# A change to a kernel

A Trainium2 kernel in raw Bass. Each change is traced through the code before it is run; then its result is given, and at the end why.

## The inputs

From the reference program:

~~~python
kernel_name = 'mk_xattn_ffn_d2_seqx_r8_073a68'
~~~

The reference program's inputs, by name, type and shape:

~~~text
x: float32 [16, 128, 128]
ctx_1024: float32 [16, 128, 128]
L0_xattn_Wq: float32 [128, 128]
L0_xattn_bq: float32 [128]
L0_xattn_Wk: float32 [128, 128]
L0_xattn_bk: float32 [128]
L0_xattn_Wv: float32 [128, 128]
L0_xattn_bv: float32 [128]
L0_xattn_Wo: float32 [128, 128]
L0_xattn_bo: float32 [128]
L0_ffn_Wr: float32 [8, 128]
L0_ffn_W1: float32 [8, 128, 512]
L0_ffn_W2: float32 [8, 512, 128]
L1_xattn_Wq: float32 [128, 128]
L1_xattn_bq: float32 [128]
L1_xattn_Wk: float32 [128, 128]
L1_xattn_bk: float32 [128]
L1_xattn_Wv: float32 [128, 128]
L1_xattn_bv: float32 [128]
L1_xattn_Wo: float32 [128, 128]
L1_xattn_bo: float32 [128]
L1_ffn_Wqkv: float32 [6, 128, 3072]
L1_ffn_q_scale: float32 [6, 64]
L1_ffn_k_scale: float32 [6, 64]
L1_ffn_Wo: float32 [6, 1024, 128]
L1_ffn_ln_g: float32 [6, 128]
L1_ffn_ln_b: float32 [6, 128]
L1_ffn_W1: float32 [6, 128, 682]
L1_ffn_b1: float32 [6, 682]
L1_ffn_W2: float32 [6, 341, 128]
L1_ffn_b2: float32 [6, 128]
~~~

## The kernel

This version passes the check below. Parts that the changes do not touch are left out, as marked.

~~~python
from contextlib import ExitStack
import numpy as np
import concourse.bass as bass
from concourse import mybir
F32 = mybir.dt.float32
BF16 = mybir.dt.bfloat16
I32 = mybir.dt.int32
U32 = mybir.dt.uint32
ALU = mybir.AluOpType
ACT = mybir.ActivationFunctionType
AX = mybir.AxisListType
P = 128
B = 16
D = 128
HEADS = 16
UH = HEADS // 2
UNITS = 2 * B
BANK = 512
LN_EPS = 1e-5
FLT_MAX = float(np.finfo(np.float32).max)
DEPTH0 = D // HEADS
SCALE0 = float(DEPTH0) ** -0.5
EXPERTS = 8
FF = 512
TOPK = 2
ROWS = B * P * TOPK
CHUNK = ROWS // EXPERTS
SCALE1 = float(D) ** -0.5
LAYERS = 6
DH = 64
INNER = HEADS * DH
WINDOW = 32
GLU = 341
GCH = [(0, 128), (128, 128), (256, GLU - 256)]
QK_SCALE = 8.0
QUAD = 4
QUADS = B // QUAD
def units(eng, body, ahead):
    for i in range(4):
        body(i // 2, i, i, lambda k: i >= k)
    with eng.Fori(2, B - 3, 2) as b0:
        for s in range(4):
            body(b0 + s // 2, b0 * 2 + s, s, lambda k: True)
    for i in range(UNITS - 4, UNITS + ahead):
        body(i // 2, i, i % 4, lambda k: i - k < UNITS)
def one(b):
    return bass.ds(b, 1)
def row(ap):
    return ap.rearrange("p o d -> p (o d)")
class Core:
    def __init__(self, nc, ctx, io):
        self.nc, self.io = nc, io
        self.sems = ctx
        sb = lambda name, shape, dt=F32: ctx.enter_context(nc.sbuf_tensor(name, shape, dt))
        self.X = sb("X", [P, B, D])
        self.ident = sb("ident", [P, P])
        self.stats = sb("ln_stats", [P, B, 6])
        self.meanvar = sb("ln_meanvar", [P, B, 2])
        self.vareps = sb("ln_vareps", [P, B])
        self.rstd = sb("ln_rstd", [P, B])
        self.minus_half = sb("minus_half", [P, B])
    def sem(self, name):
        return self.sems.enter_context(self.nc.semaphore(name))
def ln_stats_dve(dve, c, stats_done, ln_step, X):
    for b in range(B):
        dve.bn_stats(c.stats[:, b, :], X[:, b, :]).then_inc(stats_done, 1)
    dve.wait_ge(stats_done, B)
    for b in range(B):
        dve.bn_aggr(c.meanvar[:, b, :], c.stats[:, b, :]).then_inc(stats_done, 1)
    dve.wait_ge(stats_done, 2 * B)
    dve.tensor_scalar(c.vareps[:, :], c.meanvar[:, :, 1], LN_EPS, None, ALU.add).then_inc(ln_step, 1)
def ln_rstd_pool(pool, c, ln_step, rstd_done):
    pool.memset(c.minus_half[:, :], -0.5).then_inc(rstd_done, 1)
    pool.wait_ge(rstd_done, 1)
    pool.wait_ge(ln_step, 1)
    pool.tensor_tensor(c.rstd[:, :], c.vareps[:, :], c.minus_half[:, :], ALU.pow).then_inc(rstd_done, 1)
def first_attention(c):
    nc, io = c.nc, c.io
    with ExitStack() as ctx:
        sb = lambda name, shape, dt=F32: ctx.enter_context(nc.sbuf_tensor("a_" + name, shape, dt))
        ps = lambda name, shape, dt=F32: ctx.enter_context(nc.psum_tensor("a_" + name, shape, dt))
        sem = lambda name: c.sem("a_" + name)
        X = c.X
        w_raw = sb("w_raw", [P, 2, D])
        w_pad = sb("w_pad", [P, 2, 4, P])
        b_pad = sb("b_pad", [P, 2, 2, 2])
        bv_all = sb("bv_all", [P, D])
        bo_all = sb("bo_all", [P, D])
        ctx_in = sb("ctx_in", [P, 2, D])
# ... lines 90 to 110 stand in the diff
        xn_ready, t_done, xcT_ready = sem("xn_ready"), sem("t_done"), sem("xcT_ready")
# ... lines 112 to 117 stand in the diff
        @block.sync
        def _(sp):
            sp.dma_start(X[:, :, :], io["x"].rearrange("b t d -> t b d")).then_inc(ld_x, 16)
            sp.dma_start(c.ident[:, :], io["c_ident"]).then_inc(ld_w, 16)
            sp.dma_start(w_pad[:, :, :, :], io["l_w0_pad"]).then_inc(ld_w, 16)
            sp.dma_start(b_pad[:, :, :, :], io["l_b0_pad"]).then_inc(ld_w, 16)
            for n, w in enumerate(("Wv", "Wo")):
                sp.dma_start(w_raw[:, n, :], io["L0_xattn_" + w]).then_inc(ld_w, 16)
            for b in range(2):
                sp.dma_start(ctx_in[:, b, :], io["ctx_1024"][b]).then_inc(ld_ctx[b], 16)
            sp.dma_start(bv_all[:, :], io["L0_xattn_bv"].partition_broadcast(P)).then_inc(ld_w, 16)
            sp.dma_start(bo_all[:, :], io["L0_xattn_bo"].partition_broadcast(P)).then_inc(ld_w, 16)
            with sp.Fori(0, B - 3, 2) as b0:
                for p in range(2):
                    sp.wait_ge(t_done, b0 + p + 1)
                    sp.dma_start(ctx_in[:, p, :], io["ctx_1024"][bass.ds(b0 + p + 2, 1), :, :]
# ... lines 134 to 140 stand in the diff
            dve.wait_ge(ld_x, 16)
            ln_stats_dve(dve, c, stats_done, ln_step, X)
            dve.wait_ge(ld_w, 16 * 7)
            dve.wait_ge(rstd_done, 2)
            def stage(b, pb):
# ... lines 146 to 152 stand in the diff
                    dve.wait_ge(qk_proj, i + 1)
                    dve.tensor_tensor(qkT[:, u, :, :], psP[:, :, :],
                                      b_pad[:, u, :, :].rearrange("p a g -> p (a g)").unsqueeze(2)
                                      .to_broadcast([P, 4, P]), ALU.add).then_inc(qk_ready, 1)
# ... lines 157 to 169 stand in the diff
                    dve.tensor_reduce(mx[:, v, :].rearrange("p (h g) -> p h g", h=4), psS[:, :, 0:2, :],
                                      AX.X, ALU.max).then_inc(mx_done, 1)
                    dve.wait_ge(mx_done, i)
                    dve.tensor_tensor(sd[:, v, :, :].rearrange("p (h g) k -> p h g k", h=4), psS[:, :, 0:2, :],
                                      mx[:, v, :].rearrange("p (h g) -> p h g", h=4).unsqueeze(3)
                                      .to_broadcast([P, 4, 2, P]), ALU.subtract).then_inc(sd_done, 1)
                if live(4) and u == 0:
                    dve.wait_ge(wo_done, b - 1)
                    dve.tensor_tensor(proj[:, :], psT[:, 3, :], bo_all[:, :], ALU.add).then_inc(proj_done, 1)
# ... lines 179 to 194 stand in the diff
        def _(act):
            def evac_xc(b, pb):
                act.wait_ge(t_done, b + 1)
                act.activation(xcT[:, pb, :, :], psT[:, 0:2, :], ACT.Copy)\
                   .then_inc(xcT_ready, 1)
            evac_xc(0, 0)
            def body(b, i, s, live):
                u, pb = s % 2, s // 2
                if live(4) and u == 0:
                    act.wait_ge(onT_done, b - 1)
                    act.activation(onT[:, :], psT[:, 2, :], ACT.Copy).then_inc(onT_ready, 1)
                if live(2):
                    for part, bank in enumerate((psPT, psP)):
                        act.wait_ge(pt_done, i * 2 - 3 + part)
                        act.activation(prT[:, 4 * part:4 * part + 4, :], bank[:, :, :], ACT.Copy)\
# ... lines 210 to 215 stand in the diff
                       .then_inc(exp_done, 1)
            units(act, body, 3)
        @block.tensor
        def _(pe):
            pe.wait_ge(ld_w, 16 * 7)
            def transposes(b, pb):
                pe.wait_ge(xn_ready, b + 1)
                pe.wait_ge(ld_ctx[pb], b * 8 + 16 - 8 * pb)
                pe.transpose(psT[:, 0, :], xn_in[:, pb, :], c.ident[:, :])
                pe.transpose(psT[:, 1, :], ctx_in[:, pb, :], c.ident[:, :]).then_inc(t_done, 1)
            transposes(0, 0)
            def body(b, i, s, live):
                u, pb = s % 2, s // 2
                if live(0):
                    pe.wait_ge(xcT_ready, b + 1)
                    if live(1):
                        pe.wait_ge(qk_ready, i)
                    if live(3):
                        pe.wait_ge(pt_ready, i * 2 - 4)
                    for qk in range(2):
                        for g in range(2):
                            mm = pe.matmul(psP[:, 2 * qk + g, :], w_pad[:, qk, 2 * u + g, :],
                                           xcT[:, pb, qk, :], start=True, stop=True)
# ... lines 239 to 252 stand in the diff
                    if live(2):
                        pe.wait_ge(sd_done, i - 1)
                    for g in range(2):
                        for blk in range(4):
                            r = slice(32 * blk, 32 * blk + 32)
# ... lines 258 to 263 stand in the diff
                        if part == 1 and live(0):
                            pe.wait_ge(qk_ready, i + 1)
                        for n in range(4):
                            mm = pe.transpose(bank[:, n, :], pr[:, u, 4 * part + n, :], c.ident[:, :])
                        mm.then_inc(pt_done, 1)
                if live(4) and u == 0:
                    pe.wait_ge(onT_ready, b - 1)
                    pe.matmul(psT[:, 3, :], onT[:, :], w_raw[:, 1, :], start=True, stop=True).then_inc(wo_done, 1)
                if live(0) and u == 1 and live(-1):
                    if live(4):
                        pe.wait_ge(proj_done, b - 1)
                    transposes(b + 1, 1 - pb)
                if live(2):
                    q = ((s - 2) % 4) // 2
                    if live(0) and u == 0:
                        pe.wait_ge(v_ready, b + 1)
                    if live(3):
# ... lines 281 to 291 stand in the diff
    nc, io = c.nc, c.io
    with ExitStack() as ctx:
        sb = lambda name, shape, dt=F32: ctx.enter_context(nc.sbuf_tensor("b_" + name, shape, dt))
        ps = lambda name, shape, dt=F32: ctx.enter_context(nc.psum_tensor("b_" + name, shape, dt))
        sem = lambda name: c.sem("b_" + name)
        X, E, T4 = c.X, EXPERTS, CHUNK // P
        sorted_rows = nc.dram_tensor("b_sorted_rows", [ROWS, D], F32, kind="Internal").ap()
        expert_out = nc.dram_tensor("b_expert_out", [ROWS, D], F32, kind="Internal").ap()
        xn = sb("xn", [P, B, D])
        xnT = sb("xnT", [P, 2, QUAD, P])
        wrT = sb("wrT", [P, E])
        before = sb("before", [P, P])
        ones = sb("ones", [P, P])
        lower = sb("lower", [P, E, E])
        lg = sb("lg", [P, B, E])
        gt = sb("gt", [P, B, E, E])
        eq = sb("eq", [P, B, E, E])
        eql = sb("eql", [P, B, E, E])
        cnt = sb("cnt", [P, B, E, E])
        rank = sb("rank", [P, B, E])
        chosen = sb("chosen", [P, B, E])
        sel = sb("sel", [P, 2, B, E])
        tot = sb("tot", [P, E, B])
        scan = sb("scan", [P, E * B])
        start = sb("start", [P, E, B])
        pos = sb("pos", [P, B, E])
        pick = sb("pick", [P, 2, 2, B, E])
        picked = sb("picked", [P, 2, 2, B])
        where = sb("where", [P, 2, B], U32)
        dl = sb("dl", [P, B])
        ex = sb("ex", [P, B])
        den = sb("den", [P, B])
        wt = sb("wt", [P, 2, B])
        rows = sb("rows", [P, 2, T4, P])
        w1 = sb("w1", [P, 2, FF])
        w2 = sb("w2", [P, 2, FF // P, D])
        rowsT = sb("rowsT", [P, CHUNK])
        hid = sb("hid", [P, 2, FF // P, CHUNK])
        eo = sb("eo", [P, 2, T4 * D])
        got = sb("got", [P, 2, B, D])
        psT = ps("psT", [P, 4, P])
        psL = ps("psL", [P, BANK])
        psC = ps("psC", [P, BANK])
        psH = ps("psH", [P, FF // P, BANK])
        psY = ps("psY", [P, BANK])
        ld_c, ld_w, ld_r = sem("ld_c"), [sem("ld_w0"), sem("ld_w1")], [sem("ld_r0"), sem("ld_r1")]
        stats_done, ln_step, rstd_done = sem("stats_done"), sem("ln_step"), sem("rstd_done")
        xn_done, t_done, xnT_ready, lg_done = sem("xn_done"), sem("t_done"), sem("xnT_ready"), sem("lg_done")
        route = sem("route")
        choice_ready, count_done, dl_ready, ex_done = sem("choice_ready"), sem("count_done"), sem("dl_ready"), sem("ex_done")
        where_ready, scattered = sem("where_ready"), sem("scattered")
        rT_done, rT_ready, up_done, hid_ready = sem("rT_done"), sem("rT_ready"), sem("up_done"), sem("hid_ready")
        down_done, eo_ready, eo_out = sem("down_done"), sem("eo_ready"), [sem("eo_out0"), sem("eo_out1")]
        gathered, x_step = sem("gathered"), sem("x_step")
        block = ctx.enter_context(nc.Block())
        @block.sync
        def _(sp):
            sp.dma_start(wrT[:, :], io["l_wr"]).then_inc(ld_c, 16)
            sp.dma_start(before[:, :], io["c_before"]).then_inc(ld_c, 16)
            sp.dma_start(lower[:, :, :], io["c_lower"].partition_broadcast(P)).then_inc(ld_c, 16)
            def load_weights(e, p):
                sp.dma_start(w1[:, p, :], io["L0_ffn_W1"][one(e), :, :].rearrange("o k n -> k (o n)"))\
                  .then_inc(ld_w[p], 16)
                sp.dma_start(w2[:, p, :, :], io["L0_ffn_W2"][one(e), :, :].rearrange("o (c k) n -> k (o c) n", k=P))\
                  .then_inc(ld_w[p], 16)
            def load_rows(e, p):
                src = sorted_rows.rearrange("(e t p) d -> e p t d", e=E, p=P)
                sp.dma_start(rows[:, p, :, :], src[one(e), :, :, :].rearrange("o p t d -> p (o t) d"))\
                  .then_inc(ld_r[p], 16)
            def store_out(e, p):
                dst = expert_out.rearrange("(e t p) d -> e p t d", e=E, p=P)
                sp.dma_start(dst[one(e), :, :, :].rearrange("o p t d -> p (o t) d"),
                             eo[:, p, :].rearrange("p (t d) -> p t d", d=D)).then_inc(eo_out[p], 16)
            for e in range(2):
                load_weights(e, e)
            sp.wait_ge(scattered, 16 * TOPK * B)
            for e in range(2):
                load_rows(e, e)
            with sp.Fori(0, E - 3, 2) as e0:
                for p in range(2):
# ... lines 372 to 401 left out
        def _(dve):
            ln_stats_dve(dve, c, stats_done, ln_step, X)
            dve.wait_ge(rstd_done, 2)
            for b in range(B):
                dve.tensor_scalar(xn[:, b, :], X[:, b, :], c.meanvar[:, b, 0:1], c.rstd[:, b:b + 1],
                                  ALU.subtract, ALU.mult).then_inc(xn_done, 1)
# ... lines 408 to 416 left out
            mine = lg[:, :, :].unsqueeze(3).to_broadcast([P, B, E, E])
            other = lg[:, :, :].unsqueeze(2).to_broadcast([P, B, E, E])
# ... lines 419 to 422 left out
            then(dve.tensor_tensor(flat(eql[:, :, :, :]), flat(eq[:, :, :, :]),
                                   lower[:, :, :].rearrange("p e f -> p (e f)").unsqueeze(1)
                                   .to_broadcast([P, B, E * E]), ALU.mult))
# ... lines 426 to 432 left out
            for k in range(TOPK):
                dve.tensor_tensor(pick[:, 1, k, :, :], sel[:, k, :, :], lg[:, :, :], ALU.mult)\
# ... lines 435 to 438 left out
            then(dve.tensor_tensor_scan(scan[:, :], ones[:, :], flat_tot, 0.0, ALU.mult, ALU.add))
# ... lines 440 to 442 left out
            for k in range(TOPK):
                dve.tensor_tensor(pick[:, 0, k, :, :], sel[:, k, :, :], pos[:, :, :], ALU.mult)\
# ... lines 445 to 453 left out
            then(dve.reciprocal(wt[:, 0, :], den[:, :]))
            then(dve.tensor_tensor(wt[:, 1, :], wt[:, 0, :], ex[:, :], ALU.mult))
            with dve.Fori(0, E - 1, 2) as e0:
                for p in range(2):
                    e = e0 + p
                    dve.wait_ge(rT_done, e + 1)
                    dve.tensor_scalar(rowsT[:, :], psT[:, :, :].rearrange("p t n -> p (t n)"), 1.0, None, ALU.mult)\
# ... lines 461 to 464 left out
                    dve.tensor_scalar(eo[:, p, :], psY[:, :], 1.0, None, ALU.mult).then_inc(eo_ready, 1)
            dve.wait_ge(gathered, 16 * TOPK * B)
            for k in range(TOPK):
                if k:
                    dve.wait_ge(x_step, B)
                for b in range(B):
                    dve.scalar_tensor_tensor(out=X[:, b, :], in0=got[:, k, b, :], scalar=wt[:, k, b:b + 1],
                                             in1=X[:, b, :], op0=ALU.mult, op1=ALU.add).then_inc(x_step, 1)
            dve.wait_ge(x_step, 2 * B)
        @block.scalar
        def _(act):
            for q in range(QUADS):
                act.wait_ge(t_done, q + 1)
                act.activation(xnT[:, q % 2, :, :], psT[:, :, :], ACT.Copy).then_inc(xnT_ready, 1)
# ... lines 479 to 486 left out
        def _(pe):
            pe.wait_ge(ld_c, 64)
            for q in range(QUADS):
# ... lines 490 to 492 left out
                for t in range(QUAD):
                    mm = pe.transpose(psT[:, t, :], xn[:, QUAD * q + t, :], c.ident[:, :])
# ... lines 495 to 504 left out
            def rows_in(e, p):
                pe.wait_ge(ld_r[p], e * 8 + 16 - 8 * p)
                for t in range(T4):
                    mm = pe.transpose(psT[:, t, :], rows[:, p, t, :], c.ident[:, :])
# ... lines 509 to 535 left out
def second_attention(c):
    nc, io = c.nc, c.io
    with ExitStack() as ctx:
        sb = lambda name, shape, dt=F32: ctx.enter_context(nc.sbuf_tensor("c_" + name, shape, dt))
        ps = lambda name, shape, dt=F32: ctx.enter_context(nc.psum_tensor("c_" + name, shape, dt))
        sem = lambda name: c.sem("c_" + name)
# ... lines 542 to 557 left out
        rden = sb("rden", [P, 2, QUAD])
        prT = sb("prT", [P, QUAD, P])
# ... lines 560 to 563 left out
        psX, psC, psQ, psK, psV, psS, psB0, psB1 = (ps(n, [P, 4, P]) for n in
# ... lines 565 to 571 left out
        den_done, rden_done, pT_done, pT_ready = sem("den_done"), sem("rden_done"), sem("pT_done"), sem("pT_ready")
        a_done, att_done, res_done = sem("a_done"), sem("att_done"), sem("res_done")
        rT_done, rT_ready, o_done, proj_done, x_done = (sem("rT_done"), sem("rT_ready"), sem("o_done"),
                                                        sem("proj_done"), sem("x_done"))
# ... lines 576 to 587 left out
        def _(dve):
            ln_stats_dve(dve, c, stats_done, ln_step, X)
            dve.wait_ge(rstd_done, 2)
            for b in range(B):
                dve.tensor_scalar(xn[:, b, :], X[:, b, :], c.meanvar[:, b, 0:1], c.rstd[:, b:b + 1],
                                  ALU.subtract, ALU.mult).then_inc(xn_done, 1)
            dve.wait_ge(ld, 80)
            def front(q):
# ... lines 596 to 600 left out
                dve.tensor_tensor(v[:, q % 2, :, :], psV[:, :, :], bv[:, :].unsqueeze(1).to_broadcast([P, QUAD, D]),
# ... lines 602 to 605 left out
                dve.tensor_tensor(sd[:, :, :], psS[:, :, :], mx[:, :].unsqueeze(2).to_broadcast([P, QUAD, P]),
# ... lines 607 to 610 left out
                dve.reciprocal(rden[:, q % 2, :], den[:, :]).then_inc(rden_done, 1)
            def back(q):
                dve.wait_ge(a_done, q + 1)
                dve.wait_ge(rden_done, q + 1)
                dve.tensor_tensor(att[:, :, :], psB1[:, :, :], rden[:, q % 2, :].unsqueeze(2)
                                  .to_broadcast([P, QUAD, D]), ALU.mult).then_inc(att_done, 1)
# ... lines 617 to 620 left out
                dve.tensor_tensor(proj[:, :, :], psB1[:, :, :], bo[:, :].unsqueeze(1).to_broadcast([P, QUAD, D]),
                                  ALU.add).then_inc(proj_done, 1)
                dve.wait_ge(proj_done, q + 1)
# ... lines 624 to 632 left out
        def _(act):
            act.wait_ge(ld, 80)
            def front(q):
                act.wait_ge(tx_done, q + 1)
                act.activation(xnT[:, :, :], psX[:, :, :], ACT.Copy).then_inc(xnT_ready, 1)
# ... lines 638 to 641 left out
            def back(q):
                act.wait_ge(pT_done, q + 1)
                act.activation(prT[:, :, :], psB0[:, :, :], ACT.Copy).then_inc(pT_ready, 1)
                act.wait_ge(rT_done, q + 1)
                act.activation(resT[:, :, :], psB0[:, :, :], ACT.Copy).then_inc(rT_ready, 1)
# ... lines 647 to 652 left out
        def _(pe):
            pe.wait_ge(ld, 80)
            def front(q):
# ... lines 656 to 658 left out
                for t in range(QUAD):
                    mm = pe.transpose(psX[:, t, :], xn[:, QUAD * q + t, :], c.ident[:, :])
                mm.then_inc(tx_done, 1)
                for t in range(QUAD):
                    mm = pe.transpose(psC[:, t, :], ctx_in[:, QUAD * q + t, :], c.ident[:, :])
# ... lines 664 to 678 left out
            def back(q):
# ... lines 680 to 682 left out
                for t in range(QUAD):
                    mm = pe.transpose(psB0[:, t, :], pr[:, q % 2, t, :], c.ident[:, :])
# ... lines 685 to 687 left out
                if q:
                    pe.wait_ge(proj_done, q)
                for t in range(QUAD):
                    mm = pe.matmul(psB1[:, t, :], prT[:, t, :], v[:, q % 2, t, :], start=True, stop=True)
                mm.then_inc(a_done, 1)
                pe.wait_ge(res_done, q + 1)
                for t in range(QUAD):
                    mm = pe.transpose(psB0[:, t, :], res[:, t, :], c.ident[:, :])
# ... lines 696 to 705 left out
def local_transformer(c):
    nc, io = c.nc, c.io
    with ExitStack() as ctx:
        sb = lambda name, shape, dt=F32: ctx.enter_context(nc.sbuf_tensor("d_" + name, shape, dt))
        ps = lambda name, shape, dt=F32: ctx.enter_context(nc.psum_tensor("d_" + name, shape, dt))
        sem = lambda name: c.sem("d_" + name)
# ... lines 712 to 731 left out
        sq = sb("sq", [P, 2 * UH, DH])
        ss = sb("ss", [P, 2, 2 * UH])
        rn = sb("rn", [P, 2, 2 * UH])
        mhalf = sb("mhalf", [P, 2 * UH])
        raw = sb("raw", [P, 2, 2 * UH, DH])
        tc = sb("tc", [P, 2, 2 * UH, DH])
        ts = sb("ts", [P, 2, 2 * UH, DH])
        rs = sb("rs", [P, 2 * UH, DH])
        qr = sb("qr", [P, 2, 2 * UH * DH])
        qT = sb("qT", [P, 4, P])
        kT = sb("kT", [P, 4, WINDOW + P])
        v1 = sb("v1", [P, 4, UH, DH])
# ... lines 744 to 746 left out
        prT = sb("prT", [P, 2, 4, P])
        den = sb("den", [P, UH])
        rden = sb("rden", [P, UH])
# ... lines 750 to 760 left out
        psQK = ps("psQK", [P, 2, BANK])
        psV = ps("psV", [P, BANK])
        psT0 = ps("psT0", [P, 4, P])
        psT1 = ps("psT1", [P, 4, P])
        psS = ps("psS", [P, 2, BANK])
        psM = ps("psM", [P, BANK])
# ... lines 767 to 782 left out
        den_done, rden_done, norm_done, pr_done = sem("den_done"), sem("rden_done"), sem("norm_done"), sem("pr_done")
        pv_done, oT_ready, wo_done = sem("pv_done"), sem("oT_ready"), sem("wo_done")
# ... lines 785 to 815 left out
        def _(pool):
# ... lines 817 to 822 left out
            with pool.Fori(0, LAYERS) as l:
                batches, steps, quads = l * B, l * UNITS, l * QUADS
                sc = scales[:, one(l), :, :].rearrange("p o a d -> p (o a) d")
                pool.tensor_tensor(tab[:, 0:2, :], rot[:, 0:2, :], sc, ALU.mult).then_inc(tab_done, 1)
                for to, frm in ((0, DH // 2), (DH // 2, 0)):
                    pool.tensor_tensor(tab[:, 2:4, to:to + DH // 2], rot[:, 2:4, to:to + DH // 2],
                                       sc[:, :, frm:frm + DH // 2], ALU.mult).then_inc(tab_done, 1)
                pool.wait_ge(tab_done, l * 3 + 3)
                def body(b, i, s, live):
                    u = s % 2
                    if live(0):
                        pool.wait_ge(raw_done, steps + i + 1)
                        for to, frm in ((0, DH // 2), (DH // 2, 0)):
                            t = tab[:, 2:4, to:to + DH // 2].unsqueeze(2).to_broadcast([P, 2, UH, DH // 2])
                            pool.tensor_tensor(
                                ts[:, u, :, to:to + DH // 2].rearrange("p (a h) d -> p a h d", a=2),
                                raw[:, u, :, frm:frm + DH // 2].rearrange("p (a h) d -> p a h d", a=2),
                                t, ALU.mult).then_inc(ts_done, 1)
# ... lines 841 to 845 left out
                for q in range(QUADS):
# ... lines 847 to 850 left out
                    pool.tensor_tensor(yb[:, :, :], Y[:, QUAD * q:QUAD * q + QUAD, :],
                                       b2[:, :].unsqueeze(1).to_broadcast([P, QUAD, D]), ALU.add)\
                        .then_inc(yb_done, 1)
        @block.vector
        def _(dve):
# ... lines 856 to 858 left out
            dve.tensor_copy(mask[:, :].rearrange("p (c k) -> p c k", c=4),
                            mask_in[:, :].unsqueeze(1).to_broadcast([P, 4, KEYS])).then_inc(zeroed, 1)
            dve.tensor_copy(ident_bf[:, :], c.ident[:, :]).then_inc(zeroed, 1)
            ln_stats_dve(dve, c, stats_done, ln_step, X)
            dve.wait_ge(rstd_done, 2)
            for b in range(B):
                dve.tensor_scalar(Y[:, b, :], X[:, b, :], c.meanvar[:, b, 0:1], c.rstd[:, b:b + 1],
                                  ALU.subtract, ALU.mult).then_inc(layer_in, 1)
            dve.wait_ge(zeroed, 6)
            with dve.Fori(0, LAYERS) as l:
                batches, steps, quads = l * B, l * UNITS, l * QUADS
                def stage(b):
                    dve.tensor_scalar(y_in[:, :], row(Y[:, one(b), :]), 1.0, None, ALU.mult).then_inc(yin_ready, 1)
# ... lines 872 to 874 left out
                def rotated(j, t):
                    dve.wait_ge(rs_done, steps + j + 1)
                    dve.wait_ge(rn_done, steps + j + 1)
                    dve.scalar_tensor_tensor(out=qr[:, t, :].rearrange("p (h d) -> p h d", d=DH),
                                             in0=rn[:, t, :].unsqueeze(2).to_broadcast([P, 2 * UH, DH]),
                                             scalar=1e12, in1=rs[:, :, :],
                                             op0=ALU.min, op1=ALU.mult).then_inc(qr_done, 1)
                def body(b, i, s, live):
# ... lines 883 to 885 left out
                    if live(2):
# ... lines 887 to 890 left out
                        dve.reciprocal(rden[:, :], den[:, :]).then_inc(rden_done, 1)
                        dve.wait_ge(rden_done, steps + i - 1)
                        e = sd[:, u, :, :, :].rearrange("p r c k -> p (r c) k")
                        dve.tensor_tensor(e, e, rden[:, :].unsqueeze(2).to_broadcast([P, UH, KEYS]), ALU.mult)\
                           .then_inc(norm_done, 1)
                    if live(0):
# ... lines 897 to 900 left out
                        dve.tensor_tensor(tc[:, u, :, :].rearrange("p (a h) d -> p a h d", a=2),
                                          raw[:, u, :, :].rearrange("p (a h) d -> p a h d", a=2),
                                          tab[:, 0:2, :].unsqueeze(2).to_broadcast([P, 2, UH, DH]),
                                          ALU.mult).then_inc(tc_done, 1)
# ... lines 905 to 916 left out
                    if live(1):
# ... lines 918 to 923 left out
                        dve.tensor_tensor(sd[:, v, :, :, :], scores,
                                          mx[:, :, :].unsqueeze(3).to_broadcast([P, 2, 4, KEYS]),
# ... lines 926 to 928 left out
                def normalize(q):
# ... lines 930 to 940 left out
                    for t in range(QUAD):
                        dve.tensor_scalar(xn[:, v, t, :], xs[:, v, t, :], fmv[:, t, 0:1], frs[:, t:t + 1],
                                          ALU.subtract, ALU.mult).then_inc(fxn_done, 1)
                normalize(0)
                for q in range(QUADS):
                    dve.wait_ge(fT_done, quads + q + 1)
                    dve.tensor_scalar(xnT[:, :], psT0[:, :, :].rearrange("p t n -> p (t n)"), cols[:, 6:7],
                                      cols[:, 7:8], ALU.mult, ALU.add).then_inc(fT_ready, 1)
                    if q + 1 < QUADS:
                        normalize(q + 1)
                    for ch in range(3):
                        v = (3 * q + ch) % 2
                        dve.wait_ge(gate_done, quads * 3 + 3 * q + ch + 1)
                        dve.scalar_tensor_tensor(out=hid[:, ch, :], in0=pair[v][:, 0, :], scalar=cols[:, ch:ch + 1],
                                                 in1=gate[:, v, :], op0=ALU.add, op1=ALU.mult)\
# ... lines 956 to 965 left out
        def _(act):
            act.wait_ge(zeroed, 6)
            with act.Fori(0, LAYERS) as l:
                batches, steps, quads = l * B, l * UNITS, l * QUADS
                def evac_x(b):
                    act.wait_ge(t_done, batches + b + 1)
                    act.activation(xsT[0:HALF, :], tin[0:HALF, :], ACT.Copy).then_inc(xs_ready, 1)
                    act.activation(xsT[HALF:, 1:P], tin[HALF:, 0:P - 1], ACT.Copy).then_inc(xs_ready, 1)
                evac_x(0)
                def body(b, i, s, live):
# ... lines 976 to 980 left out
                    if live(0):
# ... lines 982 to 984 left out
                        act.activation(raw[:, u, :, :], psQK[:, :, :].rearrange("p a (h d) -> p (a h) d", h=UH),
                                       ACT.Copy).then_inc(raw_done, 1)
                    if live(3):
                        act.wait_ge(pT1_done, steps + i - 2)
                        act.activation(prT[:, 0, :, :], psT1[:, :, :], ACT.Copy).then_inc(pT1_ready, 1)
                        act.wait_ge(pT0_done, steps + i - 2)
                        act.activation(prT[:, 1, :, :], psT0[:, :, :], ACT.Copy).then_inc(pT0_ready, 1)
                    if live(0):
                        act.wait_ge(v_proj, steps + i + 1)
                        act.activation(v1[:, s, :, :], psV[:, :].rearrange("p (n d) -> p n d", d=DH),
                                       ACT.Copy).then_inc(v_ready, 1)
                        if live(1):
                            act.wait_ge(ss_done, steps + i)
                        act.activation(sq[:, :, :], psQK[:, :, :].rearrange("p a (h d) -> p (a h) d", h=UH),
                                       ACT.Square).then_inc(sq_done, 1)
                    if live(1):
                        act.wait_ge(kT_done, steps + i)
                        act.activation(kT[:, :, WINDOW:], psT1[:, :, :], ACT.Copy).then_inc(kT_ready, 1)
                        act.wait_ge(qT_done, steps + i)
                        act.activation(qT[:, :, :], psT0[:, :, :], ACT.Copy).then_inc(qT_ready, 1)
                    if live(3):
                        act.wait_ge(pv_done, steps + i - 2)
                        w = (s - 3) % 2
                        act.activation(oT[:, 4 * w:4 * w + 4, :].rearrange("p c q -> p (c q)"), psV[:, :], ACT.Copy)\
# ... lines 1009 to 1011 left out
                    if live(2):
                        act.wait_ge(norm_done, steps + i - 1)
                        for w in range(WINDOWS):
                            r, lo = slice(WINDOW * w, WINDOW * w + WINDOW), max(0, WINDOW * (w - 1))
                            hi = WINDOW * (w + 1)
                            act.activation(pr[r, u, :, :, lo:hi].rearrange("p r c k -> p (r c) k"),
                                           sd[r, u, :, :, KEYS - (hi - lo):].rearrange("p r c k -> p (r c) k"),
                                           ACT.Copy).then_inc(pr_done, 1)
                units(act, body, 3)
                def shifted(q):
# ... lines 1022 to 1025 left out
                    act.activation(xs[:, v, :, 0:HALF], Y[:, QUAD * q:QUAD * q + QUAD, 0:HALF], ACT.Copy)\
                       .then_inc(fxs_ready, 1)
                    act.wait_ge(sh_done, quads + q + 1)
                    act.activation(xs[:, v, :, HALF:], psV[:, 0:QUAD * HALF].rearrange("p (t n) -> p t n", t=QUAD),
                                   ACT.Copy).then_inc(fxs_ready, 1)
# ... lines 1031 to 1043 left out
        def _(pe):
            pe.wait_ge(ld_c, 16 * 4)
            pe.wait_ge(zeroed, 6)
            with pe.Fori(0, LAYERS) as l:
                batches, steps, quads = l * B, l * UNITS, l * QUADS
                def transpose_in(b):
                    pe.wait_ge(yin_ready, batches + b + 1)
                    pe.transpose(tin, y_in[:, :], c.ident[:, :]).then_inc(t_done, 1)
                transpose_in(0)
                pe.wait_ge(ld_attn, l * 32 + 32)
                def body(b, i, s, live):
                    u = s % 2
                    if live(0):
# ... lines 1057 to 1059 left out
                        for qk in range(2):
                            at = INNER * qk + UH * DH * u
                            mm = pe.matmul(psQK[:, qk, :], xsT[:, :], w_qkv[:, at:at + UH * DH],
                                           start=True, stop=True)
                        mm.then_inc(qk_proj, 1)
                    if live(3):
                        v = (s - 3) % 2
                        pe.wait_ge(pr_done, steps * 4 + i * 4 - 8)
                        for ch in range(4):
                            mm = pe.transpose(psT1[:, ch, :], pr[:, v, 0, ch, :], c.ident[:, :])
                        mm.then_inc(pT1_done, 1)
                        for ch in range(4):
                            mm = pe.transpose(psT0[:, ch, :], pr[:, v, 1, ch, :], c.ident[:, :])
                        mm.then_inc(pT0_done, 1)
                    if live(0):
# ... lines 1075 to 1078 left out
                        at = 2 * INNER + UH * DH * u
                        pe.matmul(psV[:, :], xsT[:, :], w_qkv[:, at:at + UH * DH], start=True, stop=True)\
# ... lines 1081 to 1090 left out
                    if live(1):
# ... lines 1092 to 1095 left out
                        for ch in range(4):
                            mm = pe.transpose(psT1[:, ch, :], qr[:, v, 512 + P * ch:512 + P * ch + P], c.ident[:, :])
# ... lines 1098 to 1100 left out
                        for ch in range(4):
                            mm = pe.transpose(psT0[:, ch, :], qr[:, v, P * ch:P * ch + P], c.ident[:, :])
                        mm.then_inc(qT_done, 1)
                    if live(3):
# ... lines 1105 to 1111 left out
                        for ch in range(4):
                            for r in range(2):
                                mm = pe.matmul(psV[DH * r:DH * r + DH, P * ch:P * ch + P], v1[:, q, 2 * ch + r, :],
                                               prT[:, r, ch, :], start=True, stop=True)
                        mm.then_inc(pv_done, 1)
# ... lines 1117 to 1145 left out
                for q in range(QUADS):
# ... lines 1147 to 1149 left out
                    for t in range(QUAD):
                        mm = pe.transpose(psT0[:, t, :], xn[:, q % 2, t, :], c.ident[:, :])
                    mm.then_inc(fT_done, 1)
                    pe.wait_ge(fT_ready, quads + q + 1)
                    for ch in range(3):
# ... lines 1155 to 1157 left out
                        for part in range(2):
                            mm = pe.matmul(pair[n % 2][:, part, :], w1[:, 3 * part + ch, :], xnT[:, :],
# ... lines 1160 to 1208 left out
def laid_out(inputs):
    w0 = np.zeros((P, 2, 4, 4, 32), np.float32)
    b0 = np.zeros((4, 32, 2, 2, 2), np.float32)
    for qk, name in enumerate("qk"):
        w0[:, qk, :, :, :DEPTH0] = np.asarray(inputs["L0_xattn_W" + name]).reshape(D, 4, 4, DEPTH0)
        b0[:, :DEPTH0, :, qk, :] = np.asarray(inputs["L0_xattn_b" + name]).reshape(2, 2, 4, DEPTH0).transpose(2, 3, 0, 1)
# ... lines 1215 to 1247 left out
~~~

## The check

Each version is built for the chip and then run in the instruction-level simulator with its race detector on. The run must end, and the outputs must be finite and agree with the reference within bounds. A version can fail by a data race, a semaphore race, a deadlock, NaN or inf, wrong values, a read of memory that it has not written, or a refusal by the build. The simulator fills memory that was never written with NaN and refuses most reads of bytes that still belong to an earlier tile. The race detector takes semaphore waits and drains, with what follows from them, as order. Queue order serves between TensorE's matmuls and transposes, except in the row-tile case below; on another engine it does not order a compute instruction's write after an earlier compute instruction's read, whatever the distance. It also counts as data races, when nothing orders them, two engines on one PSUM bank and 32-partition quadrant, reads included; two matmuls from different row tiles of one tiling mode into one bank and quadrant; and two Pool instructions in which different Q7 cores both read or both write the same 16 partitions, the cores being counted from each operand's start partition. A wait on an engine's compute instruction covers its earlier compute instructions. Most reads of SBUF or PSUM bytes last written under another tensor's name are refused, padding included.

## Change 1, to the kernel above

~~~diff
--- before.py
+++ after.py
@@ -90,21 +90,21 @@
         xn_in = sb("xn_in", [P, 2, D])
         xcT = sb("xcT", [P, 2, 2, P])
         qkT = sb("qkT", [P, 2, 4, P])
-        v1 = sb("v1", [P, 2, HEADS, DEPTH0 + 1])
+        v1 = sb("v1", [P, 2, HEADS, 32])
         mx = sb("mx", [P, 2, UH])
         sd = sb("sd", [P, 2, UH, P])
         pr = sb("pr", [P, 2, UH, P])
         prT = sb("prT", [P, UH, P])
         rden = sb("rden", [P, UH])
+        opT = sb("opT", [P, 2, P])
         on = sb("on", [P, 2, D])
         onT = sb("onT", [P, D])
         proj = sb("proj", [P, D])
         psT = ps("psT", [P, 4, P])
         psP = ps("psP", [P, 4, P])
         psPT = ps("psPT", [P, 4, P])
-        psO = ps("psO", [P, BANK])
+        psO = ps("psO", [P, 4, P])
         psS = ps("psS", [P, 4, 4, P])
-        OW = UH * (DEPTH0 + 1)
         ld_w, ld_x, ld_ctx = sem("ld_w"), sem("ld_x"), [sem("ld_ctx0"), sem("ld_ctx1")]
         vones = sem("vones")
         stats_done, ln_step, rstd_done = sem("stats_done"), sem("ln_step"), sem("rstd_done")
@@ -112,6 +112,7 @@
         qk_proj, qk_ready, v_proj, v_ready = sem("qk_proj"), sem("qk_ready"), sem("v_proj"), sem("v_ready")
         s_done, mx_done, sd_done, exp_done = sem("s_done"), sem("mx_done"), sem("sd_done"), sem("exp_done")
         pt_done, pt_ready, pv_done, rden_done = sem("pt_done"), sem("pt_ready"), sem("pv_done"), sem("rden_done")
+        opT_ready, op_done = sem("opT_ready"), sem("op_done")
         on_done, onT_done, onT_ready = sem("on_done"), sem("onT_done"), sem("onT_ready")
         wo_done, proj_done, x_done = sem("wo_done"), sem("proj_done"), sem("x_done")
         block = ctx.enter_context(nc.Block())
@@ -134,7 +135,8 @@
                                  .rearrange("o t d -> t (o d)")).then_inc(ld_ctx[p], 16)
         @block.gpsimd
         def _(pool):
-            pool.memset(v1[:, :, :, DEPTH0:], 1.0).then_inc(vones, 1)
+            pool.memset(v1[:, :, :, DEPTH0 + 1:], 0.0).then_inc(vones, 1)
+            pool.memset(v1[:, :, :, DEPTH0:DEPTH0 + 1], 1.0).then_inc(vones, 1)
             ln_rstd_pool(pool, c, ln_step, rstd_done)
         @block.vector
         def _(dve):
@@ -146,7 +148,7 @@
                 dve.tensor_scalar(xn_in[:, pb, :], row(X[:, one(b), :]), c.meanvar[:, one(b), 0],
                                   c.rstd[:, one(b)], ALU.subtract, ALU.mult).then_inc(xn_ready, 1)
             stage(0, 0)
-            dve.wait_ge(vones, 1)
+            dve.wait_ge(vones, 2)
             def body(b, i, s, live):
                 u, pb = s % 2, s // 2
                 if live(0):
@@ -157,13 +159,24 @@
                     if u == 0:
                         dve.wait_ge(v_proj, b + 1)
                         dve.tensor_tensor(v1[:, pb, :, 0:DEPTH0],
-                                          psO[:, 0:D].rearrange("p (n d) -> p n d", d=DEPTH0),
+                                          psO[:, 2, :].rearrange("p (n d) -> p n d", d=DEPTH0),
                                           bv_all[:, :].rearrange("p (n d) -> p n d", d=DEPTH0),
                                           ALU.add).then_inc(v_ready, 1)
                     elif live(-1):
                         if live(2):
                             dve.wait_ge(t_done, b)
                         stage(b + 1, 1 - pb)
+                if live(3):
+                    q = ((s - 3) % 4) // 2
+                    o = psO[:, 0:2, :].rearrange("p g (n d) -> p (g n) d", d=32)
+                    dve.wait_ge(op_done, i - 2)
+                    dve.reciprocal(rden[:, :], o[:, :, DEPTH0]).then_inc(rden_done, 1)
+                    dve.wait_ge(rden_done, i - 2)
+                    dve.tensor_tensor(on[:, q, 64 * (1 - u):64 * (1 - u) + 64]
+                                      .rearrange("p (n d) -> p n d", d=DEPTH0),
+                                      o[:, :, 0:DEPTH0],
+                                      rden[:, :].unsqueeze(2).to_broadcast([P, UH, DEPTH0]),
+                                      ALU.mult).then_inc(on_done, 1)
                 if live(1):
                     v = 1 - u
                     dve.wait_ge(s_done, i)
@@ -179,16 +192,6 @@
                     dve.wait_ge(proj_done, b - 1)
                     dve.tensor_tensor(row(X[:, one(b - 2), :]), proj[:, :], row(X[:, one(b - 2), :]),
                                       ALU.add).then_inc(x_done, 1)
-                if live(2):
-                    q = ((s - 2) % 4) // 2
-                    o = psO[:, 0:OW].rearrange("p (n d) -> p n d", d=DEPTH0 + 1)
-                    dve.wait_ge(pv_done, i - 1)
-                    dve.reciprocal(rden[:, :], o[:, :, DEPTH0]).then_inc(rden_done, 1)
-                    dve.wait_ge(rden_done, i - 1)
-                    dve.tensor_tensor(on[:, q, 64 * u:64 * u + 64].rearrange("p (n d) -> p n d", d=DEPTH0),
-                                      o[:, :, 0:DEPTH0],
-                                      rden[:, :].unsqueeze(2).to_broadcast([P, UH, DEPTH0]),
-                                      ALU.mult).then_inc(on_done, 1)
             units(dve, body, 3)
             dve.wait_ge(x_done, B)
         @block.scalar
@@ -210,6 +213,9 @@
                            .then_inc(pt_ready, 1)
                 if live(0) and u == 1 and live(-1):
                     evac_xc(b + 1, 1 - pb)
+                if live(2):
+                    act.wait_ge(pv_done, i - 1)
+                    act.activation(opT[:, :, :], psO[:, 0:2, :], ACT.Copy).then_inc(opT_ready, 1)
                 if live(1):
                     act.wait_ge(sd_done, i)
                     act.activation(pr[:, 1 - u, :, :], sd[:, 1 - u, :, :], ACT.Exp, scale=SCALE0)\
@@ -239,14 +245,14 @@
                     mm.then_inc(qk_proj, 1)
                     if u == 0:
                         if live(3):
-                            pe.wait_ge(on_done, i - 2)
-                        pe.matmul(psO[:, 0:D], xcT[:, pb, 1, :], w_raw[:, 0, :],
+                            pe.wait_ge(opT_ready, i - 2)
+                        pe.matmul(psO[:, 2, :], xcT[:, pb, 1, :], w_raw[:, 0, :],
                                   start=True, stop=True).then_inc(v_proj, 1)
-                if live(4) and u == 0:
-                    pe.wait_ge(on_done, i - 2)
-                    if not live(0):
-                        pe.wait_ge(proj_done, b - 2)
-                    pe.transpose(psT[:, 2, :], on[:, pb, :], c.ident[:, :]).then_inc(onT_done, 1)
+                if live(3):
+                    pe.wait_ge(opT_ready, i - 2)
+                    for g in range(2):
+                        mm = pe.transpose(psO[:, g, :], opT[:, g, :], c.ident[:, :])
+                    mm.then_inc(op_done, 1)
                 if live(1):
                     v = 1 - u
                     pe.wait_ge(qk_ready, i)
@@ -258,6 +264,11 @@
                             mm = pe.matmul(psS[:, blk, g, :], qkT[r, v, g, :], qkT[r, v, 2 + g, :],
                                            start=True, stop=True)
                     mm.then_inc(s_done, 1)
+                if live(4) and u == 0:
+                    pe.wait_ge(on_done, i - 2)
+                    if not live(0):
+                        pe.wait_ge(proj_done, b - 2)
+                    pe.transpose(psT[:, 2, :], on[:, pb, :], c.ident[:, :]).then_inc(onT_done, 1)
                 if live(2):
                     pe.wait_ge(exp_done, i - 1)
                     for part, bank in enumerate((psPT, psP)):
@@ -281,11 +292,10 @@
                         pe.wait_ge(on_done, i - 2)
                     for part in range(2):
                         pe.wait_ge(pt_ready, i * 2 - 3 + part)
-                        for blk in (2 * part, 2 * part + 1):
-                            for g in range(2):
-                                n = 4 * g + blk
-                                mm = pe.matmul(psO[:, n * 9:n * 9 + 9], prT[:, 2 * blk + g, :],
-                                               v1[:, q, UH * u + n, :], start=True, stop=True)
+                        for g in range(2):
+                            for blk in (2 * part, 2 * part + 1):
+                                mm = pe.matmul(psO[32 * blk:32 * blk + 32, g, :], v1[:, q, UH * u + 4 * g + blk, :],
+                                               prT[:, 2 * blk + g, :], start=True, stop=True)
                     mm.then_inc(pv_done, 1)
             units(pe, body, 3)
 def expert_ffn(c):
~~~

### Trace

1. The diff, hunk by hunk.
 - Allocations: `v1` widens from 9 to 32 columns per head; `opT` [P,2,P] is new; `psO` becomes [P,4,P], still 512 fp32, one bank; `OW` goes.
 - Semaphores: `opT_ready` and `op_done` are new.
 - Pool: two memsets on `v1` (columns 9.. to 0, column 8 to 1), so `vones` reaches 2; DVE waits for 2.
 - DVE: the V bias add reads `psO[:, 2, :]`. Normalisation moves from `live(2)` to `live(3)`, before the score stage, behind `op_done`.
 - ACT: a new copy of `psO[:, 0:2, :]` to `opT`, after `evac_xc`.
 - PE: the V projection writes `psO[:, 2, :]` and waits on `opT_ready`. New transposes of `opT` into `psO[:, g, :]` follow. The `on` transpose moves below the scores. PV now has V stationary and writes `psO[32*blk:32*blk+32, g, :]`.

2. Space and padding. `v1` grows from 1152 to 4096 bytes per partition and `opT` adds 1024, which is small growth. Columns 0:8 of `v1` come from DVE, 8 from one memset and 9:32 from the other. PE reads `v1` after `v_ready`, whose first increment follows `dve.wait_ge(vones, 2)`. The two memsets write disjoint bytes from the same start partition, so each core stays on its own partitions.

3. PV shape. The stationary operand is `v1[:, q, head, :]`, [128,32], and the moving one is `prT` [128,128]. The output is 32 partitions by 128 columns, starting at 0/32/64/96. K is 128, so these are column tiles of a single row tile. Each matmul has `start=True` and never accumulates, so the clearing of bits over the bank and quadrant loses no data. All 128 partitions of slots 0 and 1 are filled by 4 blocks times 2 groups. The operands are legal.

4. Layout. The transpose gives [query, g, 32*blk+d]; `o` flattens it to head 4*g+blk, and column 8 is the denominator. This matches `UH * u + 4 * g + blk`. At body i DVE handles unit i-3, of parity 1-u, and writes `on[:, q, 64*(1-u):...]`. For i=4, s=0: q = ((-3)%4)//2 = 0 and half 1, which is unit 3's half, but unit 3 would belong to batch 1. Recounting: i-3 is 1, batch 0, half 1. That is right.

5. Counts. ACT at body i brings `opT_ready` to i-1, so PE's wait for i-2 at body i uses body i-1's copy. PE then brings `op_done` to i-2; DVE waits for i-2 and brings `on_done` to i-2. At i=3 all are 1; at i=10 all are 8. At the last body, i=34, PE transposes unit 31 and `op_done` is 32. PE's `on` transpose waits for `on_done` i-2; at i=4 that is 2, units 0 and 1, which is batch 0.

6. Could the engines wait in a circle? In body i, PE does QK, V, the opT transposes and scores; DVE does qkT, v1, `on`, then max and subtract. PE's `on_done` wait comes after the transposes DVE needs. ACT's first wait, `onT_done`, comes after that, and PE reaches it using only ACT's body i-1 work. ACT's `pv_done` wait for i-1 needs `pt_ready`, which ACT issues earlier in the same body. `evac_xc` needs `t_done`, issued by PE before PV. No cycle appears.

7. Now the accesses to bank `psO`, in order. PV at body i-1 writes slots 0 and 1; ACT reads them after `pv_done`. The V projection at body i waits for `opT_ready` i-2, so ACT's read is over. DVE's earlier read of the bank, for `on_done` i-3, was waited on before PV of body i-1. The V projection write is therefore ordered after both.

8. What separates DVE's read of slot 2 from the next PE write? DVE runs `dve.wait_ge(v_proj, b + 1)` and then reads `psO[:, 2, :]`, signalling `v_ready`. On PE, directly after the matmul with `.then_inc(v_proj, 1)`, come `if live(3): pe.wait_ge(opT_ready, i - 2)` and `pe.transpose(psO[:, g, :], opT[:, g, :], ...)`. For u == 0 that wait was just met before the V projection, so it holds nothing.

9. Run it by hand. At i=0 and i=2 `live(3)` is false, and PV sits behind `v_ready` b+1. At i=3, u=1, there is no V projection. At i=4 (first loop trip, s=0, b=2) PE waits `opT_ready` 2, projects V, raises `v_proj` to 3, waits `opT_ready` 2 again and transposes into slots 0 and 1. DVE waits `v_proj` 3 and reads slot 2. PE's `v_ready` 3 wait stands much later, before PV. `qk_ready` 5 is raised before the V read and waited on only in the pr transposes, also later.

10. Could DVE's read be forced before the transposes some other way? The transposes' only dependency is ACT's body 3 copy, which knows nothing of DVE's body 4. DVE's read likewise does not wait for `op_done`. The two are unordered either way. The columns are disjoint, yet all four slots share one 2 KiB bank and both operands span all four quadrants. The Trainium skill's PSUM page says TensorE writing while VectorE reads the same bank and quadrant collides, even at disjoint columns. The same occurs at every even i from 4 to 30.

11. Other places. `opT` is rewritten at body i after `pv_done` i-1, which follows PE's read in the same body. `v1[:, pb]` is rewritten after `v_proj`, which follows the PV reads of batch b-2 in PE's in-order matmul completion. In `psT`, the `on` transpose in the drain waits for `proj_done` b-2; in the steady state the odd body's `proj_done` b-1 wait covers it. These close.

12. Weighing. Layout, counts and progress hold. The one fault is the missing order between DVE's slot 2 read and PE's opT transposes in bank `psO`, first met at i=4 and independent of the schedule, since no semaphore path joins them. The forecast is a data race reported as a PSUM bank conflict.

Verdict before the run: it fails with a data race (chance of passing: 4 in 100).

### Result

The version failed with a data race.

~~~text
PsumBankConflict: PSUM bank conflict (core 0): DVE READ(a_psO) and the earlier PE WRITE(a_psO) both use PSUM bank 3, partitions 0-31, and nothing orders them: the earlier instruction is PE instruction #89 and engine DVE is only synchronized with PE instructions through #87.
Prior Instruction I-686 :  PE Matmult out=[dt.float32@a_psO_set+128:[[512, 128], [1, 128]]] in=[dt.float32@ident_set:[[128, 128], [1, 128]], dt.float32@a_opT_set+128:[[256, 128], [1, 128]]] start_tensor_calc=True stop_tensor_calc=True is_transpose=True tile_size=(128, 128) tile_position=(0, 0)  update:S[a_op_done]++1
Current Instruction I-182 : DVE TensorTensor wait:S[a_v_proj]>=R[DVE_tmp_179] out=[dt.float32@a_v1_set:[[1024, 128], [32, 16], [1, 8]]] in=[dt.float32@a_psO_set+256:[[512, 128], [1, 128]], dt.float32@a_bv_all_set:[[128, 128], [1, 128]]] op=AluOpType.add  update:S[a_v_ready]++1
~~~

## Trying a fix

Steps 8 and 10 found this fault: PE #89 is the opT transpose into slot 1 (a_psO+128), DVE's I-182 is the V read of slot 2 (+256), and DVE is synchronized with PE only through #87. The transposes have to wait for `v_ready`.

~~~diff
--- before.py
+++ after.py
@@ -251,4 +251,6 @@
                 if live(3):
                     pe.wait_ge(opT_ready, i - 2)
+                    if live(0) and u == 0:
+                        pe.wait_ge(v_ready, b + 1)
                     for g in range(2):
                         mm = pe.transpose(psO[:, g, :], opT[:, g, :], c.ident[:, :])
~~~

At even bodies PE now holds the transposes until DVE's slot 2 read has raised `v_ready` to b+1. That read precedes DVE's `op_done` wait and needs only `qk_proj` and `v_proj`, both already issued, so no circle forms. The older `v_ready` wait still serves i=2. PV's `on_done` wait guards the other DVE reads. The remaining risk is a fault elsewhere that the early stop hid, such as a wrong value in the column-tiled PV; it looks small. Chance of passing: 90 in 100.

The patched version passed the check.

The pass confirms that no further fault follows under the checker; the patched version was not run on a chip. The patch cures the fault: PE's transposes at even i from 4 to 30 now follow DVE's V read, and their overlap with it is given up. From i=4 on, the older `v_ready` wait is redundant. The forecast's "needs only `qk_proj` and `v_proj`" holds within the body; earlier waits, such as `s_done` i-1 in body i-1, come first.

## Why change 1 failed

The deciding rule is on the Trainium skill's PSUM page: two engines must not access one bank and quadrant at once, even at disjoint columns. Before the change, from i=2 on, PE's next `psO` write after the projection was PV, behind `pe.wait_ge(v_ready, b + 1)`. On a chip an overlap raises `PSUM_COLLISION`, and the colliding read mostly returns wrong data. Overlap is possible, because only a wait that is already met stands between the projection and the transposes (not run).

The trace in hindsight. The forecast before the first run was right. Steps 8 to 10 decided it: the `opT_ready` i-2 wait was already spent before the projection, and `v_ready` was awaited only later, before PV. In step 9, "waited on only in the pr transposes" holds for body 4 alone: body 5 waits for `qk_ready` 5 again, before its QK projection and before its scores, which is later still and changes nothing. Step 9 also speaks of PV at i=0, where none runs; DVE's read there is ordered before the next projection by PE's `qk_ready` 2 wait at i=2. The patched version's pass supports, under the checker, step 6 on progress, steps 4 and 5 on layout and counts, and step 11 on buffer reuse, since the patch only adds a wait, one that step 11 does not use. No second fault showed.

To carry over. When new TensorE writes are put into a PSUM bank and 32-partition quadrant between a matmul there and the wait that used to protect its reader on another engine, check that the reader is ordered against those writes too, even when they touch other columns of the bank.
